# A change to a kernel

A Trainium2 kernel in raw Bass. Each change is traced through the code before it is run; then its result is given, and at the end why.

## The inputs

The reference program's inputs, by name, type and shape:

~~~text
L0_attn_a_x: float32 [16, 512, 128]
L0_attn_a_W_in: float32 [128, 512]
L0_attn_a_conv_w: float32 [4, 1, 256]
L0_attn_a_conv_b: float32 [256]
L0_attn_a_W_x: float32 [256, 96]
L0_attn_a_W_dt: float32 [64, 256]
L0_attn_a_b_dt: float32 [256]
L0_attn_a_A_log: float32 [256, 16]
L0_attn_a_D: float32 [256]
L0_attn_a_W_out: float32 [256, 128]
L0_attn_b_Wq: float32 [256, 128]
L0_attn_b_Wk: float32 [256, 128]
L0_attn_b_Wv: float32 [512, 128]
L0_attn_b_Wa: float32 [8, 128]
L0_attn_b_A_log: float32 [8]
L0_attn_b_dt_bias: float32 [8]
L0_attn_b_q_conv_w: float32 [256, 1, 4]
L0_attn_b_k_conv_w: float32 [256, 1, 4]
L0_attn_b_v_conv_w: float32 [512, 1, 4]
L0_attn_b_Wg: float32 [512, 128]
L0_attn_b_Wo: float32 [128, 512]
L0_attn_b_o_norm_w: float32 [64]
L0_ffn_gamma1: float32 [128]
L0_ffn_Wq: float32 [128, 128]
L0_ffn_bq: float32 [128]
L0_ffn_Wdown: float32 [128, 64]
L0_ffn_bdown: float32 [64]
L0_ffn_Wup: float32 [64, 256]
L0_ffn_bup: float32 [256]
L0_ffn_Wo: float32 [128, 128]
L0_ffn_bo: float32 [128]
L0_ffn_gamma2: float32 [128]
L0_ffn_Wg: float32 [128, 8]
L0_ffn_bg: float32 [8]
L0_ffn_We: float32 [8, 128, 128]
~~~

## The kernel

This version passes the check below. Parts that the changes do not touch are left out, as marked.

~~~python
import concourse.bass as bass
from concourse import mybir
from contextlib import ExitStack, contextmanager
F32 = mybir.dt.float32
BF16 = mybir.dt.bfloat16
ALU = mybir.AluOpType
ACT = mybir.ActivationFunctionType
AXX = mybir.AxisListType.X
P = 128
B = 16
T = 512
DM = 128
NT = T // P
LN_EPS = 1e-5
CH = 256
CT = CH // P
ST = 16
RK = 64
TAPS = 4
PAD = TAPS - 1
# ... lines 21 to 23 left out
EX = 8
RMS_EPS = 1e-6
RH = 8
RN = 32
RV = 64
HH = 2
J = RH // HH
# ... lines 31 to 38 left out
class Batch:
    def __init__(self, i, c):
        self.i, self.c, self.slot = i, c, c % 2
    def index(self):
        return self.i * 2 + self.c
    def count(self, per=1, k=None):
        return self.i * (2 * per) + self.c * per + (per if k is None else k)
    def slot_count(self, per):
        return self.i * per + (self.c // 2 + 1) * per
    def near(self, d):
        return Batch(self.i, self.c + d)
class Chain:
    def __init__(self, eng, sem, per=0):
        self.eng, self.sem, self.per, self.i, self.n = eng, sem, per, 0, 0
    def round(self, i):
        self.i, self.n = i, 0
    def __call__(self, ins):
        self.n += 1
        ins.then_inc(self.sem, 1)
        self.eng.wait_ge(self.sem, self.i.count(self.per, self.n) if isinstance(self.i, Batch) else self.i * self.per + self.n)
    def end(self):
        assert self.n == self.per, self.n
def alloc(nc, ctx, tag=""):
    def sb(name, shape, dt=F32):
        return ctx.enter_context(nc.sbuf_tensor(tag + name, shape, dt))
    def sem(name):
        return nc.alloc_semaphore(tag + name)
# ... lines 66 to 70 left out
def bc(ap, *shape):
    return ap.broadcast_to(list(shape))
# ... lines 73 to 76 left out
    for tb in range(NT):
        last = nc.vector.bn_stats(stats[:, tb, :], src[:, tb, :])
    link(last)
    nc.vector.memset(stats[:, NT, :], 0.0)
    for tb in range(NT):
        last = nc.vector.bn_aggr(mv[:, tb, :], stats[:, tb, :])
    link(last)
def power(pool, dst, src, exponent):
    return pool.tensor_tensor(dst, src, exponent, ALU.pow)
def normalise(nc, src, dst, mv, rstd):
    for tb in range(NT):
        last = nc.vector.tensor_scalar(dst[:, tb, :], src[:, tb, :], mv[:, tb, 0:1], rstd[:, tb:tb + 1],
                                       ALU.subtract, ALU.mult)
    return last
def rows(x, b):
    return x[b].rearrange("(n p) d -> p n d", p=P)
def state_space(nc, x_in, x_out, w):
    RA, RB, RS, RP, RC = 4, 3, 4, 4, 3
    NK = ST * CT
    with layer_scope(nc) as ctx:
        sb, sem = alloc(nc, ctx)
# ... lines 98 to 109 left out
        ident = sb("ss_ident", [P, P])
        pick = sb("ss_pick", [96, 2 * ST, P], BF16)
        xt = sb("ss_xt", [P, NT, DM])
        xn = sb("ss_xn", [P, NT, DM])
# ... lines 114 to 118 left out
        minus_half = sb("ss_minus_half", [P, NT])
        zT = sb("ss_zT", [P, PAD + T])
# ... lines 121 to 123 left out
        eg = sb("ss_eg", [P, CT, T])
# ... lines 125 to 138 left out
        ps = ctx.enter_context(nc.psum_tensor("ss_ps", [P, 8, 512], F32))
        weights_in, ident_ready, taps_ready = sem("ss_weights_in"), sem("ss_ident_ready"), sem("ss_taps_ready")
        a_exp, pool_step, dve_step = sem("ss_a_exp"), sem("ss_pool_step"), sem("ss_dve_step")
        x_loaded, z_ready, zT_ps, zT_ready = sem("ss_x_loaded"), sem("ss_z_ready"), sem("ss_zT_ps"), sem("ss_zT_ready")
        h_ps, gate_ps, u_ready, eh_ready = sem("ss_h_ps"), sem("ss_gate_ps"), sem("ss_u_ready"), sem("ss_eh_ready")
        eg_ready, h_ready, gate_ready = sem("ss_eg_ready"), sem("ss_h_ready"), sem("ss_gate_ready")
# ... lines 145 to 149 left out
        yT_ready, out_ps, xn_ready, stored = sem("ss_yT_ready"), sem("ss_out_ps"), sem("ss_xn_ready"), sem("ss_stored")
# ... lines 151 to 193 left out
        def _(act):
            act.wait_ge(weights_in, NW * 16)
            act.activation(a_neg[:, :, :], a_log[:, :, :], ACT.Exp).then_inc(a_exp, 1)
            with act.Fori(0, B) as i:
# ... lines 198 to 210 left out
                for n in range(ST):
                    for ct in range(CT):
# ... lines 213 to 215 left out
                        act.activation(dA[:, k % RA, :], dt[:, ct, :], ACT.Exp,
                                       scale=a_neg[:, ct, n:n + 1]).then_inc(dA_ready, 1)
# ... lines 218 to 361 left out
def pipelined(eng, body):
    first = Batch(0, 0)
    body(None, None, first)
    body(None, first, first.near(1))
    with eng.Fori(0, B // 2 - 1) as i:
        for c in (1, 2):
            n = Batch(i, c)
            body(n.near(-1), n, n.near(1))
    last = Batch(0, B - 1)
    body(last.near(-1), last, None)
    body(last, None, None)
def feed_forward(nc, tag, x_in, x_out, w):
# ... lines 374 to 376 left out
    with layer_scope(nc) as ctx:
        sb, sem = alloc(nc, ctx, tag)
        ident = sb("ident", [P, P])
        wq, wdown = sb("wq", [P, DM]), sb("wdown", [P, LAT])
        wup = sb("wup", [LAT, 2 * DM])
        wo, wg, we = sb("wo", [P, DM]), sb("wg", [P, EX]), sb("we", [P, EX, DM])
        g1, g2, bdown = sb("g1", [P, 1]), sb("g2", [P, 1]), sb("bdown", [LAT, 1])
        b_q, b_up, bo, bg = sb("b_q", [P, DM]), sb("b_up", [P, 2 * DM]), sb("bo", [P, DM]), sb("bg", [P, EX])
        minus_half = sb("minus_half", [P, NT])
        xt, xc, z, zb = sb("xt", [P, 2, NT, DM]), sb("xc", [P, 2, NT, DM]), sb("z", [P, NT, DM]), sb("zb", [P, 2, NT, DM])
# ... lines 387 to 397 left out
        mix, comb, xn = sb("mix", [P, 2, EX, DM]), sb("comb", [P, NT, DM]), sb("xn", [P, NT, DM])
        ps = ctx.enter_context(nc.psum_tensor(tag + "ps", [P, 8, 512], F32))
        weights_in, pool_step, consts_ready = sem("weights_in"), sem("pool_step"), sem("consts_ready")
# ... lines 401 to 405 left out
        qk_ready, s_ps, s_ready, p_ready, pv_ready = sem("qk_ready"), sem("s_ps"), sem("s_ready"), sem("p_ready"), sem("pv_ready")
        o_done, attn_ready, attnT_ps, attnT_ready = sem("o_done"), sem("attn_ready"), sem("attnT_ps"), sem("attnT_ready")
        wo_ps, ms2_ready, r2_ready, xr_ready = sem("wo_ps"), sem("ms2_ready"), sem("r2_ready"), sem("xr_ready")
        h2_ready, h2T_ps, h2T_ready, lg_ps, lg_ready, eg_ready = sem("h2_ready"), sem("h2T_ps"), sem("h2T_ready"), sem("lg_ps"), sem("lg_ready"), sem("eg_ready")
        gates_ready, ex_ps, mixed, summed, xn_ready, stored = sem("gates_ready"), sem("ex_ps"), sem("mixed"), sem("summed"), sem("xn_ready"), sem("stored")
# ... lines 411 to 448 left out
        def _(pool):
# ... lines 450 to 465 left out
            def body(post, mid, pre):
                if pre:
                    pool.wait_ge(var_ready, pre.count())
                    power(pool, rstd[:, :], var[:, :], minus_half[:, :]).then_inc(rstd_ready, 1)
                if post:
                    pool.wait_ge(ms2_ready, post.count())
                    power(pool, r2[:, :], ms2[:, :], minus_half[:, :]).then_inc(r2_ready, 1)
                if pre:
                    pool.wait_ge(ms_ready, pre.count())
                    power(pool, r1[:, :], ms[:, :], minus_half[:, :]).then_inc(r1_ready, 1)
                if mid:
                    values(mid, 0)
                if pre:
                    pool.wait_ge(z_ready, pre.count())
                    pool.wait_ge(r1_ready, pre.count())
                    pool.tensor_tensor(hn[:, :, :], z[:, :, :], bc(r1[:, :].unsqueeze(2), P, NT, DM),
                                       ALU.mult).then_inc(h_ready, 1)
                if mid:
                    values(mid, 1)
                if post:
                    pool.wait_ge(xc_ready, post.count())
                    pool.tensor_tensor(xr[:, :, :], x1[:, :, :], xc[:, post.slot, :, :], ALU.add).then_inc(xr_ready, 1)
                if pre:
                    pool.tensor_tensor(zb[:, pre.slot, :, :], z[:, :, :], bc(bo[:, :].unsqueeze(1), P, NT, DM),
                                       ALU.add).then_inc(zb_ready, 1)
                if mid:
                    values(mid, 2)
                    values(mid, 3)
            pipelined(pool, body)
        @block.scalar
        def _(act):
# ... lines 497 to 500 left out
            def body(post, mid, pre):
                if post:
                    act.wait_ge(attnT_ps, post.count())
                    act.activation(attnT[:, :], ps[:, TURN, :], ACT.Copy).then_inc(attnT_ready, 1)
                if mid:
                    exponentials(mid, 0)
                    exponentials(mid, 1)
                if post:
                    act.wait_ge(h2T_ps, post.count())
                    act.activation(h2T[:, :], ps[:, TURN, :], ACT.Copy, scale=g2[:, :]).then_inc(h2T_ready, 1)
                    act.wait_ge(lg_ready, post.count())
                    act.activation(lg[:, :, :], lg[:, :, :], ACT.Exp).then_inc(eg_ready, 1)
                if mid:
                    exponentials(mid, 2)
                if pre:
                    act.wait_ge(hT_ps, pre.count())
                    act.activation(hT[:, :], ps[:, KV0, :], ACT.Copy, scale=g1[:, :]).then_inc(hT_ready, 1)
                    if post:
                        act.wait_ge(xr_ready, post.count())
                    act.wait_ge(x_loaded[pre.slot], pre.slot_count(16))
                    act.activation(xc[:, pre.slot, :, :], xt[:, pre.slot, :, :], ACT.Copy).then_inc(xc_ready, 1)
                    act.wait_ge(qd_ps, pre.count())
                    act.activation(down[:, :], ps[0:LAT, KV0 + 1, :], ACT.Identity, bias=bdown[:, :]).then_inc(down_ready, 1)
                if mid:
                    exponentials(mid, 3)
                if post:
                    act.wait_ge(gates_ready, post.count())
                    for tb in range(NT):
                        if tb >= 2:
                            act.wait_ge(summed, post.count(NT, tb - 1))
                        for half in range(2):
                            act.wait_ge(ex_ps, post.count(2 * NT, 2 * tb + half + 1))
                            for e in range(half * HE, (half + 1) * HE):
                                last = act.activation(mix[:, tb % 2, e, :],
                                                      ps[:, EX0 + half, (e % HE) * DM:(e % HE + 1) * DM],
                                                      ACT.Copy, scale=lg[:, tb, e:e + 1])
                            last.then_inc(mixed, 1)
            pipelined(act, body)
        @block.vector
        def _(dve):
# ... lines 541 to 608 left out
            def scaled(n):
                dve.wait_ge(r2_ready, n.count())
                nc.vector.tensor_tensor(h2[:, :, :], x1[:, :, :], bc(r2[:, :].unsqueeze(2), P, NT, DM),
                                        ALU.mult).then_inc(h2_ready, 1)
# ... lines 613 to 619 left out
            def gates(n):
                dve.wait_ge(eg_ready, n.count())
                post_link(nc.vector.tensor_reduce(out=gsum[:, :], in_=lg[:, :, :], op=ALU.add, axis=AXX))
                post_link(nc.vector.reciprocal(gsum[:, :], gsum[:, :]))
                nc.vector.tensor_tensor(lg[:, :, :], lg[:, :, :], bc(gsum[:, :].unsqueeze(2), P, NT, EX),
                                        ALU.mult).then_inc(gates_ready, 1)
            def experts(n, tb):
                dve.wait_ge(mixed, n.count(2 * NT, 2 * tb + 2))
                nc.vector.tensor_reduce(out=comb[:, tb, :], in_=mix[:, tb % 2, :, :].rearrange("p e f -> p f e"),
                                        op=ALU.add, axis=AXX).then_inc(summed, 1)
                if tb == NT - 1:
                    dve.wait_ge(summed, n.count(NT))
                    dve.wait_ge(xr_ready, n.count())
                    dve.wait_ge(stored, n.count(16))
                    nc.vector.tensor_tensor(xn[:, :, :], xr[:, :, :], comb[:, :, :], ALU.add).then_inc(xn_ready, 1)
                    post_link.end()
            def body(post, mid, pre):
                if mid:
                    scores(mid, 0)
                    scores(mid, 1)
                if pre:
                    statistics(pre)
                if mid:
                    less_maximum(mid, 0)
                if post:
                    attended(post)
                if mid:
                    scores(mid, 2)
                if pre:
                    normalised(pre, mid)
                if mid:
                    less_maximum(mid, 1)
                if post:
                    scaled(post)
                if mid:
                    weighted(mid, 0)
                    scores(mid, 3)
                if post:
                    logits(post)
                if mid:
                    less_maximum(mid, 2)
                    weighted(mid, 1)
                if post:
                    gates(post)
                if mid:
                    less_maximum(mid, 3)
                if pre:
                    projected(pre)
                if post:
                    experts(post, 0)
                if mid:
                    weighted(mid, 2)
                if post:
                    experts(post, 1)
                    experts(post, 2)
                if mid:
                    weighted(mid, 3)
                if post:
                    experts(post, 3)
            pipelined(dve, body)
        @block.tensor
        def _(pe):
            pe.wait_ge(weights_in, NW * 16)
            pe.wait_ge(consts_ready, 1)
            def scores(n, tb):
                pe.wait_ge(qk_ready, n.count(NT, tb + 1))
                if tb >= 2:
                    pe.wait_ge(s_ready, n.count(NT, tb - 1))
# ... lines 688 to 695 left out
            def body(post, mid, pre):
# ... lines 697 to 703 left out
                if post:
# ... lines 705 to 708 left out
                    last.then_inc(wo_ps, 1)
# ... lines 710 to 722 left out
                if pre:
                    pe.wait_ge(h_ready, pre.count())
# ... lines 725 to 727 left out
                    pe.wait_ge(hT_ready, pre.count())
# ... lines 729 to 733 left out
                    pe.wait_ge(down_ready, pre.count())
# ... lines 735 to 747 left out
def normalised_columns(nc, x_in, zt_d):
    with layer_scope(nc) as ctx:
        sb, sem = alloc(nc, ctx)
        ident, minus_half = sb("nz_ident", [P, P]), sb("nz_minus_half", [P, NT])
        xt, z, zT = sb("nz_xt", [P, 2, NT, DM]), sb("nz_z", [P, NT, DM]), sb("nz_zT", [P, 2, PAD + T])
        stats, mv = sb("nz_stats", [P, NT + 1, 6]), sb("nz_mv", [P, NT, 2])
        var, rstd = sb("nz_var", [P, NT]), sb("nz_rstd", [P, NT])
        ps = ctx.enter_context(nc.psum_tensor("nz_ps", [P, 2, 512], F32))
        pool_step, consts_ready, dve_step = sem("nz_pool_step"), sem("nz_consts_ready"), sem("nz_dve_step")
        x_loaded = [sem("nz_x_loaded0"), sem("nz_x_loaded1")]
        stored = [sem("nz_stored0"), sem("nz_stored1")]
# ... lines 759 to 762 left out
        def _(sp):
            for a in range(2):
                sp.dma_start(xt[:, a, :, :], rows(x_in, a)).then_inc(x_loaded[a], 16)
            with sp.Fori(0, B // 2 - 1) as i:
                for a in range(2):
                    sp.wait_ge(z_ready, i * 2 + a + 1)
                    sp.dma_start(xt[:, a, :, :], rows(x_in, i * 2 + 2 + a)).then_inc(x_loaded[a], 16)
        @block.gpsimd
        def _(pool):
# ... lines 772 to 775 left out
            pool.memset(minus_half[:, :], -0.5).then_inc(consts_ready, 1)
            pool.wait_ge(consts_ready, 1)
            with pool.Fori(0, B) as i:
                pool.wait_ge(var_ready, i + 1)
                power(pool, rstd[:, :], var[:, :], minus_half[:, :]).then_inc(rstd_ready, 1)
        @block.vector
        def _(dve):
            link = Chain(dve, dve_step, 4)
            with dve.Fori(0, B // 2) as i:
                link.round(i)
                for a in range(2):
                    dve.wait_ge(x_loaded[a], i * 16 + 16)
                    norm_statistics(nc, link, xt[:, a, :, :], stats, mv)
                    nc.vector.tensor_scalar(var[:, :], mv[:, :, 1], LN_EPS, None, ALU.add).then_inc(var_ready, 1)
                    dve.wait_ge(rstd_ready, i * 2 + a + 1)
                    dve.wait_ge(zT_ps, i * 2 + a)
                    normalise(nc, xt[:, a, :, :], z, mv, rstd).then_inc(z_ready, 1)
# ... lines 793 to 804 left out
        def _(act):
            act.wait_ge(consts_ready, 1)
            with act.Fori(0, B // 2) as i:
                for a in range(2):
                    act.wait_ge(zT_ps, i * 2 + a + 1)
                    act.wait_ge(stored[a], i * 16)
                    act.activation(zT[:, a, PAD:PAD + T], ps[:, 0, :], ACT.Copy).then_inc(zT_ready, 1)
                    act.wait_ge(zT_ready, i * 2 + a + 1)
                    act.dma_start(zt_d[:, i * 2 + a, :], zT[:, a, :]).then_inc(stored[a], 16)
            for a in range(2):
                act.wait_ge(stored[a], B // 2 * 16)
def projections(nc, zt_d, k_d, q_d, d_d, v_d, w):
    NP = T // PCH
    KD, VD = RH * RN, RH * RV
    VT = P // B
    NV = PCH // VT
    with layer_scope(nc) as ctx:
        sb, sem = alloc(nc, ctx)
# ... lines 823 to 836 left out
        ps = ctx.enter_context(nc.psum_tensor("pr_ps", [P, 8, 512], F32))
        weights_in, pool_step, consts_ready, a_ready, taps_ready = sem("pr_weights_in"), sem("pr_pool_step"), sem("pr_consts_ready"), sem("pr_a_ready"), sem("pr_taps_ready")
        dve_step = sem("pr_dve_step")
# ... lines 840 to 842 left out
        v_ps, v_exp, v_ready, stored = sem("pr_v_ps"), sem("pr_v_exp"), sem("pr_v_ready"), sem("pr_stored")
# ... lines 844 to 847 left out
        def _(sp):
            for dst, src in ((wq[:, :], w["Wq"]), (wk[:, :], w["Wk"]), (wv[:, :], w["Wv"]), (wa[:, :], w["Wa"])):
                sp.dma_start(dst, src).then_inc(weights_in, 16)
            for dst, src, n in ((cq, w["q_conv_w"], KD), (ck, w["k_conv_w"], KD), (cv, w["v_conv_w"], VD)):
                sp.dma_start(dst[:, :, :], bc(src.unsqueeze(0), P, TAPS, n)).then_inc(weights_in, 16)
            for j in range(J):
                sp.dma_start(a_log[RN * j:RN * (j + 1), :], bc(w["A_log"][j:j + 1, :], RN, HH)).then_inc(weights_in, 16)
                sp.dma_start(dt_b[RN * j:RN * (j + 1), :], bc(w["dt_bias"][j:j + 1, :], RN, HH)).then_inc(weights_in, 16)
            with sp.Fori(0, NP) as i:
                sp.wait_ge(z_ready, i)
                sp.dma_start(zb[:, :, :], zt_d[:, :, bass.ds(i * PCH, PAD + PCH)]).then_inc(z_in, 16)
                sp.wait_ge(d_ready, i + 1)
                for c in range(2):
                    sp.dma_start(d_d[i * 2 + c], dec[:, c, :, :, :].rearrange("p h b t -> p (h b t)")).then_inc(stored, 16)
                sp.wait_ge(kq_ready, i * 4 + 4)
                for c in range(2):
                    for a, dst in enumerate((q_d, k_d)):
                        sp.dma_start(dst[i * 2 + c], kq[:, a, c, :, :, :].rearrange("p h b t -> p (h b t)")).then_inc(stored, 16)
                sp.wait_ge(v_ready, i * NV + NV)
                for m in range(NV):
                    for h in range(HH):
                        sp.dma_start(v_d[h, bass.ds(i * PCH + m * VT, VT)].rearrange("t (b j) v -> (t b) (j v)", j=J),
                                     vv[:, m, h * J * RV:(h + 1) * J * RV]).then_inc(stored, 16)
            sp.wait_ge(stored, NP * NST * 16)
            for dst in (k_d, q_d, d_d):
                sp.dma_start(dst[2 * NP:2 * NP + 2], dst[0:2]).then_inc(stored, 16)
            sp.dma_start(v_d[:, T:T + PCH], v_d[:, 0:PCH]).then_inc(stored, 16)
            sp.wait_ge(stored, (NP * NST + 4) * 16)
        @block.gpsimd
        def _(pool):
# ... lines 878 to 882 left out
            pool.affine_select(out=blocks, in_=blocks, compare_op=ALU.is_ge, fill=0.0, base=RN - 1,
                               pattern=[[RN, J], [0, RN]], channel_multiplier=-1).then_inc(consts_ready, 1)
        @block.scalar
        def _(act):
            act.wait_ge(weights_in, NW * 16)
            act.activation(a_exp[:, :], a_log[:, :], ACT.Exp).then_inc(a_ready, 1)
            act.wait_ge(a_ready, 1)
            with act.Fori(0, NP) as i:
                act.wait_ge(z_in, i * 16 + 16)
                act.wait_ge(v_ps, i * NV)
                act.activation(zc[:, :].rearrange("p (t b) -> p b t", b=B), zb[:, :, :], ACT.Copy).then_inc(z_ready, 1)
                act.wait_ge(kq_ps, i + 1)
                act.activation(ex[:, :, :], ps[:, 0:4, :], ACT.Exp, scale=-1.0).then_inc(kq_exp, 1)
                act.wait_ge(du_ready, i + 1)
                act.activation(de[:, :, :], de[:, :, :], ACT.Exp, scale=-1.0).then_inc(de_ready, 1)
                for m in range(NV):
                    act.wait_ge(v_ps, i * NV + m + 1)
                    act.activation(ve[:, m, :], ps[:, 6 + m % 2, :], ACT.Exp, scale=-1.0).then_inc(v_exp, 1)
                act.wait_ge(kq_silu, i + 1)
                act.activation(sq[:, :, :], act_kq[:, :, :], ACT.Square).then_inc(kq_sq, 1)
# ... lines 903 to 905 left out
                act.wait_ge(stored, i * NST * 16)
                for h in range(HH):
                    last = act.activation(dec[:, :, h, :, :].rearrange("p c b t -> p c t b"),
                                          du[:, h, :].rearrange("p (c t b) -> p c t b", b=B, c=2), ACT.Exp,
                                          scale=-1.0)
# ... lines 911 to 914 left out
        def _(dve):
            dve.wait_ge(weights_in, NW * 16)
            for c, m, n in ((cq, wq, KD), (ck, wk, KD), (cv, wv, VD)):
                nc.vector.tensor_tensor(c[:, :, :], c[:, :, :], bc(m[:, :].unsqueeze(1), P, TAPS, n), ALU.mult)
            nc.vector.tensor_copy(wa_rep[:, :, :, :], bc(wa[:, :].rearrange("p (h j) -> p h j", h=HH).unsqueeze(3), P, HH, J, RN)).then_inc(taps_ready, 1)
# ... lines 920 to 922 left out
            with dve.Fori(0, NP) as i:
# ... lines 924 to 928 left out
                nc.vector.scalar_tensor_tensor(out=de[:, :, :], in0=du[:, :, :], scalar=-1.0, in1=du[:, :, :],
                                               op0=ALU.mult, op1=ALU.max).then_inc(du_ready, 1)
# ... lines 931 to 933 left out
                nc.vector.tensor_tensor(act_kq[:, :, :], act_kq[:, :, :], ps[:, 0:4, :], ALU.mult).then_inc(kq_silu, 1)
                for m in range(NV):
# ... lines 936 to 938 left out
                    if m == 0:
                        dve.wait_ge(stored, i * NST * 16)
                    nc.vector.tensor_tensor(vv[:, m, :], ve[:, m, :], ps[:, 6 + m % 2, :], ALU.mult).then_inc(v_ready, 1)
# ... lines 942 to 951 left out
                for a in range(2):
                    for h in range(HH):
                        def by_chunk(t):
                            return t[:, a * HH + h, :].rearrange("p (c t b) -> p c t b", b=B, c=2)
                        nc.vector.tensor_tensor(kq[:, a, :, h, :, :].rearrange("p c b t -> p c t b"),
                                                by_chunk(act_kq), by_chunk(sq), ALU.mult).then_inc(kq_ready, 1)
# ... lines 958 to 960 left out
        def _(pe):
            pe.wait_ge(taps_ready, 1)
            pe.wait_ge(consts_ready, 1)
            pe.wait_ge(weights_in, NW * 16)
            with pe.Fori(0, NP) as i:
# ... lines 966 to 972 left out
                for h in range(HH):
                    last = nc.tensor.matmul(ps[:, 4 + h, :], wa_rep[:, h, :, :].rearrange("p j n -> p (j n)"),
                                            zc[:, PAD * B:(PAD + PCH) * B], start=True, stop=True)
# ... lines 976 to 987 left out
def recurrence(nc, k_d, q_d, d_d, v_d, sq_d):
    SR = 2 * TCH
    NB = SR // BLK
    LD = 16 * (3 + HH)
    with layer_scope(nc) as ctx:
        sb, sem = alloc(nc, ctx)
        kc, qc, dc = sb("rc_kc", [P, 2, G, TCH]), sb("rc_qc", [P, 2, G, TCH]), sb("rc_dc", [P, 2, G, TCH])
        vc = sb("rc_vc", [P, 2, TCH, RV])
        kb, qb = sb("rc_kb", [P, 2, BLK, P]), sb("rc_qb", [P, 2, BLK, P])
        kt = sb("rc_kt", [P, 2, GRP, NC, P])
        state = sb("rc_state", [P, 2, G * RV])
        faded, arg = sb("rc_faded", [P, G * RV]), sb("rc_arg", [P, G * RV])
        delta = sb("rc_delta", [P, 2, CW])
        ring = sb("rc_ring", [P, 2, BLK, CW])
        ident = sb("rc_ident", [P, P])
        neg_head, one_head = sb("rc_neg_head", [P, J]), sb("rc_one_head", [P, J])
        own4, neg_own = sb("rc_own4", [P, NC, CG]), sb("rc_neg_own", [P, CG])
        ps = ctx.enter_context(nc.psum_tensor("rc_ps", [P, 8, 512], F32))
# ... lines 1006 to 1018 left out
        def _(sp):
            def load(par, chunk, t0):
                for dst, src in ((kc, k_d), (qc, q_d), (dc, d_d)):
                    sp.dma_start(dst[:, par, :, :].rearrange("p g t -> p (g t)"), src[chunk]).then_inc(chunk_in[par], 16)
                for h in range(HH):
                    sp.dma_start(vc[h * B * J:(h + 1) * B * J, par, :, :],
# ... lines 1025 to 1027 left out
            with sp.Fori(0, T // SR) as i:
                for blk in range(NB):
                    sp.wait_ge(q_copied, i * SR + (blk + 1) * BLK)
                    for c in range(NC):
                        for g in range(CG):
                            p0 = 32 * c + J * g
                            sp.dma_start(sq_d[p0:p0 + J, bass.ds(i * SR + blk * BLK, BLK), :],
                                         ring[p0:p0 + J, blk % 2, :, g * RV:(g + 1) * RV]).then_inc(ring_out[blk % 2], 16)
# ... lines 1036 to 1043 left out
        def _(pool):
            link = Chain(pool, pool_step)
            link(pool.memset(ident[:, :], 0.0))
            diagonal(pool, link, ident[:, :], 0, [[-1, P]])
            for m, value in ((neg_head, -1.0), (one_head, 1.0)):
                link(pool.memset(m[:, :], value))
                link(pool.affine_select(out=m[:, :], in_=m[:, :], compare_op=ALU.is_ge, fill=0.0, base=0,
                                        pattern=[[-RN, J]], channel_multiplier=1))
                link(pool.affine_select(out=m[:, :], in_=m[:, :], compare_op=ALU.is_ge, fill=0.0, base=RN - 1,
                                        pattern=[[RN, J]], channel_multiplier=-1))
            link(pool.memset(own4[:, :, :], -1.0))
            link(pool.affine_select(out=own4[:, :, :], in_=own4[:, :, :], compare_op=ALU.is_ge, fill=0.0, base=0,
                                    pattern=[[-32, NC], [-J, CG]], channel_multiplier=1))
            link(pool.affine_select(out=own4[:, :, :], in_=own4[:, :, :], compare_op=ALU.is_ge, fill=0.0, base=J - 1,
                                    pattern=[[32, NC], [J, CG]], channel_multiplier=-1))
            pool.memset(kt[:, :, :, :, :], 0.0).then_inc(consts_ready, 1)
            with pool.Fori(0, T // SR) as i:
                for s in range(SR):
# ... lines 1062 to 1064 left out
                    for c in range(NC):
                        pool.wait_ge(state_ready, i * SR * NC + NC * s + c + 1)
                        pool.tensor_tensor(faded[:, cols(c)].rearrange("p (g v) -> p g v", v=RV),
                                           state[:, (s + 1) % 2, cols(c)].rearrange("p (g v) -> p g v", v=RV),
                                           bc(dc[:, par, c * CG:(c + 1) * CG, s % TCH].unsqueeze(2), P, CG, RV),
                                           ALU.mult).then_inc(faded_ready, 1)
        @block.vector
        def _(dve):
            dve.wait_ge(consts_ready, 1)
            nc.vector.tensor_reduce(out=neg_own[:, :], in_=own4[:, :, :].rearrange("p c g -> p g c"), op=ALU.add,
                                    axis=AXX).then_inc(own_ready, 1)
# ... lines 1076 to 1078 left out
            def build(dst, slot, src, half, par, head, done):
                nc.vector.tensor_tensor(
                    dst[:, slot, :, :].rearrange("p t (g j) -> p t g j", j=J),
                    bc(src[:, par, :, half * BLK:(half + 1) * BLK].rearrange("p g t -> p t g").unsqueeze(3), P, BLK, G, J),
                    bc(head[:, :].unsqueeze(1).unsqueeze(1), P, BLK, G, J), ALU.mult).then_inc(done, 1)
# ... lines 1084 to 1086 left out
            with dve.Fori(0, T // SR) as i:
                for s in range(SR):
                    dve.wait_ge(r_ps, i * SR + s + 1)
                    nc.vector.tensor_tensor(delta[:, s % 2, :].rearrange("p (g v) -> p g v", v=RV),
                                            ps[:, RB + s % 2, :].rearrange("p (g v) -> p g v", v=RV),
                                            bc(neg_own[:, :].unsqueeze(2), P, CG, RV), ALU.mult).then_inc(delta_ready, 1)
                    for c in range(NC):
                        dve.wait_ge(up_ps, i * SR * NC + NC * s + c + 1)
                        dve.wait_ge(faded_ready, i * SR * NC + NC * s + c + 1)
                        nc.vector.tensor_tensor(arg[:, cols(c)], faded[:, cols(c)], ps[:, c, :],
                                                ALU.add).then_inc(arg_ready, 1)
# ... lines 1098 to 1107 left out
        def _(act):
            def copy_turned(slot, c0, n):
                for c in range(c0, c0 + n):
                    act.activation(kt[32 * c:32 * c + 32, slot, :, c, :],
                                   ps[32 * c:32 * c + 32, TB, :].rearrange("p (t m) -> p t m", t=GRP),
                                   ACT.Copy).then_inc(kt_copied, 1)
            def copy_answer(i, s):
# ... lines 1115 to 1117 left out
                act.activation(ring[:, s // BLK % 2, s % BLK, :], ps[:, QB, :], ACT.Copy).then_inc(q_copied, 1)
# ... lines 1119 to 1121 left out
            with act.Fori(0, T // SR) as i:
# ... lines 1123 to 1138 left out
        def _(pe):
            def place_values(bank, par, t):
                for c in range(NC):
                    last = nc.tensor.matmul(ps[32 * c:32 * c + 32, bank, :].rearrange("p (g v) -> p g v", v=RV),
                                            ident[:, 32 * c:32 * c + 32], bc(vc[:, par, t, :].unsqueeze(1), P, CG, RV),
                                            start=True, stop=False, skip_group_check=True)
            def turn_keys(slot, first):
                for t in range(GRP):
                    last = nc.tensor.transpose(ps[:, TB, t * P:(t + 1) * P], kb[:, slot, first + t, :], ident[:, :])
# ... lines 1148 to 1161 left out
            with pe.Fori(0, T // SR) as i:
# ... lines 1163 to 1179 left out
                    for c in range(NC):
                        nc.tensor.matmul(ps[:, c, :], kt[:, grp % 2, s % GRP, c, :], delta[:, s % 2, :],
                                         start=True, stop=True).then_inc(up_ps, 1)
                    if s % GRP == 0:
                        n = grp + 1
                        if n % 2 == 0:
                            pe.wait_ge(k_built, i * NB + n // 2 + 1)
                        turn_keys(n // 2 % 2, (n % 2) * GRP)
                    if (s + 1) % TCH == 0:
                        par = (s + 1) // TCH % 2
                        pe.wait_ge(chunk_in[par], i * LD + (2 * LD if par == 0 else LD))
                    place_values(RB + (s + 1) % 2, (s + 1) // TCH % 2, (s + 1) % TCH)
                answer(i, SR - 1)
# ... lines 1193 to 1231 stand in the diff
            link(pool.memset(ident[:, :], 0.0))
# ... lines 1233 to 1308 stand in the diff
    def layer(prefix):
        return {name[len(prefix):]: ap for name, ap in ins.items() if name.startswith(prefix)}
    x1, x2, x3 = (scratch(f"x{n}", [B, T, DM]) for n in (1, 2, 3))
    zt_d = scratch("zt_d", [P, B, PAD + T])
    chunks = T // TCH + 2
    k_d, q_d, d_d = (scratch(n, [chunks, P, G * TCH]) for n in ("k_d", "q_d", "d_d"))
    v_d = scratch("v_d", [HH, T + 2 * TCH, B * J, RV])
    sq_d = scratch("sq_d", [P, T, RV])
    a, b, f = layer("L0_attn_a_"), layer("L0_attn_b_"), layer("L0_ffn_")
    state_space(nc, a["x"], x1, a)
    feed_forward(nc, "f1_", x1, x2, f)
    normalised_columns(nc, x2, zt_d)
    projections(nc, zt_d, k_d, q_d, d_d, v_d, b)
    recurrence(nc, k_d, q_d, d_d, v_d, sq_d)
    outputs(nc, x2, x3, zt_d, sq_d, b)
    feed_forward(nc, "f2_", x3, out, f)
def kernel(**inputs):
    import numpy as _np
    import concourse.bacc as _bacc
# ... lines 1328 to 1334 stand in the diff
    nc = _bacc.Bacc("TRN2", target_bir_lowering=False, num_devices=1)
    arrays, ins = {}, {}
    for name, value in inputs.items():
        a = _np.asarray(value)
        if name in column:
# ... lines 1340 to 1346 stand in the diff
        elif name in taps:
            a = a[:, 0, :].T
        elif name in by_half:
            a = a.reshape(2, 4).T
        a = _np.ascontiguousarray(a)
        arrays[f"in_{name}"] = a
        ins[name] = nc.dram_tensor(f"in_{name}", a.shape, _mybir.dt.from_np(a.dtype), kind="ExternalInput").ap()
    out = nc.dram_tensor("out_x", (16, 512, 128), _mybir.dt.float32, kind="ExternalOutput").ap()
    hybrid(nc, ins, out)
    r = _run(nc, [arrays], core_ids=[0])
    return r.results[0]["out_x"]
~~~

## The check

Each version is built for the chip and then run in the instruction-level simulator with its race detector on. The run must end, and the outputs must be finite and agree with the reference within bounds. A version can fail by a data race, a semaphore race, a deadlock, NaN or inf, wrong values, a read of memory that it has not written, or a refusal by the build. The simulator fills memory that was never written with NaN and refuses most reads of bytes that still belong to an earlier tile.

## Change 1, to the kernel above

~~~diff
--- before.py
+++ after.py
@@ -1193,39 +1193,49 @@
 def outputs(nc, x_in, x_out, zt_d, sq_d, w):
     VD = RH * RV
     NVT = VD // P
+    OT, WO = 4, 6
     with layer_scope(nc) as ctx:
         sb, sem = alloc(nc, ctx)
         ident, minus_half = sb("po_ident", [P, P]), sb("po_minus_half", [P, NT, RH])
-        wg, wo, onorm = sb("po_wg", [P, VD]), sb("po_wo", [P, NVT, DM]), sb("po_onorm", [P, RV])
-        xt, xn, zT = sb("po_xt", [P, NT, DM]), sb("po_xn", [P, NT, DM]), sb("po_zT", [P, T])
-        s = sb("po_s", [P, NT, VD])
-        e, eg, o, o2 = sb("po_e", [P, NT, VD]), sb("po_eg", [P, NT, VD]), sb("po_o", [P, NT, VD]), sb("po_o2", [P, NT, VD])
+        wg, wo, onorm = sb("po_wg", [P, VD]), sb("po_wo", [P, NVT, DM]), sb("po_onorm", [P, 1])
+        xt, xn, zT = sb("po_xt", [P, NT, DM]), sb("po_xn", [P, NT, DM]), sb("po_zT", [P, 2, T])
+        s, e, o2 = sb("po_s", [P, 2, NT, VD]), sb("po_e", [P, NT, VD]), sb("po_o2", [P, NT, VD])
+        o, eg, y = sb("po_o", [P, NT, VD]), sb("po_eg", [P, NT, VD]), sb("po_y", [P, 2, NT, VD])
         ssum, rms = sb("po_ssum", [P, NT, RH]), sb("po_rms", [P, NT, RH])
         oT = sb("po_oT", [P, 2, VD])
         ps = ctx.enter_context(nc.psum_tensor("po_ps", [P, 8, 512], F32))
         weights_in, pool_step, consts_ready, dve_step = sem("po_weights_in"), sem("po_pool_step"), sem("po_consts_ready"), sem("po_dve_step")
-        loaded, g_ps, eg_ready, es_ready = sem("po_loaded"), sem("po_g_ps"), sem("po_eg_ready"), sem("po_es_ready")
-        o_ready, sq_ready, ss_ready, rms_ready, y_ready = sem("po_o_ready"), sem("po_sq_ready"), sem("po_ss_ready"), sem("po_rms_ready"), sem("po_y_ready")
+        loaded = [sem("po_loaded0"), sem("po_loaded1")]
+        xt_loaded, wo_ready = sem("po_xt_loaded"), sem("po_wo_ready")
+        g_ps, eg_ready, s_ready, sq_ready = sem("po_g_ps"), sem("po_eg_ready"), sem("po_s_ready"), sem("po_sq_ready")
+        o_ready, o2_ready, oe_ready, ss_ready, rms_ready, y_ready = sem("po_o_ready"), sem("po_o2_ready"), sem("po_oe_ready"), sem("po_ss_ready"), sem("po_rms_ready"), sem("po_y_ready")
         oT_ps, oT_ready, wo_ps, xn_ready, stored = sem("po_oT_ps"), sem("po_oT_ready"), sem("po_wo_ps"), sem("po_xn_ready"), sem("po_stored")
         block = ctx.enter_context(nc.Block())
-        NL = 2 + NT * HH
+        NL = 1 + NT * HH
         sq_v = sq_d.rearrange("(h b j) t v -> b h t j v", h=HH, j=J)
         @block.sync
         def _(sp):
             for dst, src in ((wg[:, :], w["Wg"]), (wo[:, :, :], w["Wo"].rearrange("(c p) n -> p c n", p=P)),
-                             (onorm[:, :], bc(w["o_norm_w"], P, RV))):
+                             (onorm[0:RV, :], w["o_norm_w"]), (onorm[RV:P, :], w["o_norm_w"])):
                 sp.dma_start(dst, src).then_inc(weights_in, 16)
-            with sp.Fori(0, B) as i:
-                sp.wait_ge(xn_ready, i)
-                sp.dma_start(xt[:, :, :], rows(x_in, i)).then_inc(loaded, 16)
-                sp.dma_start(zT[:, :], zt_d[:, i, PAD:PAD + T]).then_inc(loaded, 16)
-                for tb in range(NT):
-                    for h in range(HH):
-                        sp.dma_start(s[:, tb, h * J * RV:(h + 1) * J * RV].rearrange("p (j v) -> p j v", j=J),
-                                     sq_v[i, h, tb * P:(tb + 1) * P]).then_inc(loaded, 16)
-                sp.wait_ge(xn_ready, i + 1)
-                sp.dma_start(rows(x_out, i), xn[:, :, :]).then_inc(stored, 16)
-            sp.wait_ge(stored, B * 16)
+            sp.sem_inc(stored, 16)
+            def body(post, mid, pre):
+                if pre:
+                    if post:
+                        sp.wait_ge(o_ready, post.count())
+                        sp.wait_ge(g_ps, post.count())
+                    sp.dma_start(zT[:, pre.slot, :], zt_d[:, pre.index(), PAD:PAD + T]).then_inc(loaded[pre.slot], 16)
+                    for tb in range(NT):
+                        for h in range(HH):
+                            sp.dma_start(s[:, pre.slot, tb, h * J * RV:(h + 1) * J * RV].rearrange("p (j v) -> p j v", j=J),
+                                         sq_v[pre.index(), h, tb * P:(tb + 1) * P]).then_inc(loaded[pre.slot], 16)
+                if post:
+                    sp.wait_ge(xn_ready, post.count())
+                    sp.dma_start(rows(x_out, post.index()), xn[:, :, :]).then_inc(stored, 16)
+                if mid:
+                    sp.dma_start(xt[:, :, :], rows(x_in, mid.index())).then_inc(xt_loaded, 16)
+            pipelined(sp, body)
+            sp.wait_ge(stored, B * 16 + 16)
         @block.gpsimd
         def _(pool):
             link = Chain(pool, pool_step)
@@ -1233,76 +1243,89 @@
             diagonal(pool, link, ident[:, :], 0, [[-1, P]])
             pool.memset(minus_half[:, :, :], -0.5).then_inc(consts_ready, 1)
             pool.wait_ge(consts_ready, 1)
-            with pool.Fori(0, B) as i:
-                pool.wait_ge(ss_ready, i + 1)
-                power(pool, rms[:, :, :], ssum[:, :, :], minus_half[:, :, :]).then_inc(rms_ready, 1)
+            def body(post, mid, pre):
+                if mid:
+                    pool.wait_ge(ss_ready, mid.count())
+                    power(pool, rms[:, :, :], ssum[:, :, :], minus_half[:, :, :]).then_inc(rms_ready, 1)
+                    pool.wait_ge(rms_ready, mid.count())
+                    pool.wait_ge(oe_ready, mid.count())
+                    pool.tensor_tensor(y[:, mid.slot, :, :].rearrange("p n (h v) -> p (n h) v", v=RV),
+                                       o[:, :, :].rearrange("p n (h v) -> p (n h) v", v=RV),
+                                       bc(rms[:, :, :].rearrange("p n h -> p (n h)").unsqueeze(2), P, NT * RH, RV),
+                                       ALU.mult).then_inc(y_ready, 1)
+            pipelined(pool, body)
         @block.scalar
         def _(act):
-            with act.Fori(0, B) as i:
-                act.wait_ge(loaded, (i * NL + NL) * 16)
-                act.activation(e[:, :, :], s[:, :, :], ACT.Exp, scale=-1.0).then_inc(es_ready, 1)
-                act.wait_ge(g_ps, i + 1)
-                act.activation(eg[:, :, :], ps[:, 0:NT, :], ACT.Exp, scale=-1.0).then_inc(eg_ready, 1)
-                act.wait_ge(o_ready, i + 1)
-                act.activation(o2[:, :, :], o[:, :, :], ACT.Square).then_inc(sq_ready, 1)
-                for tb in range(NT):
-                    act.wait_ge(oT_ps, i * NT + tb + 1)
-                    act.activation(oT[:, tb % 2, :], ps[:, 4 + tb % 2, :], ACT.Copy).then_inc(oT_ready, 1)
+            def body(post, mid, pre):
+                if mid:
+                    act.wait_ge(loaded[mid.slot], mid.slot_count(NL * 16))
+                    act.activation(e[:, :, :], s[:, mid.slot, :, :], ACT.Sigmoid).then_inc(s_ready, 1)
+                    act.activation(s[:, mid.slot, :, :], s[:, mid.slot, :, :], ACT.Square).then_inc(sq_ready, 1)
+                    act.wait_ge(g_ps, mid.count())
+                    if post:
+                        act.wait_ge(oe_ready, post.count())
+                    act.activation(eg[:, :, :], ps[:, 0:NT, :], ACT.Sigmoid).then_inc(eg_ready, 1)
+                    act.wait_ge(o_ready, mid.count())
+                    act.activation(o2[:, :, :], o[:, :, :], ACT.Square).then_inc(o2_ready, 1)
+                if post:
+                    for tb in range(NT):
+                        act.wait_ge(oT_ps, post.count(NT, tb + 1))
+                        act.activation(oT[:, tb % 2, :], ps[:, OT + tb % 2, :], ACT.Copy).then_inc(oT_ready, 1)
+            pipelined(act, body)
         @block.vector
         def _(dve):
-            dve.wait_ge(weights_in, 3 * 16)
-            link = Chain(dve, dve_step, 8)
-            with dve.Fori(0, B) as i:
-                link.round(i)
-                dve.wait_ge(es_ready, i + 1)
-                link(nc.vector.tensor_scalar(e[:, :, :], e[:, :, :], 1.0, None, ALU.add))
-                link(nc.vector.reciprocal(e[:, :, :], e[:, :, :]))
-                link(nc.vector.tensor_tensor(o[:, :, :], s[:, :, :], s[:, :, :], ALU.mult))
-                nc.vector.tensor_tensor(o[:, :, :], o[:, :, :], e[:, :, :], ALU.mult).then_inc(o_ready, 1)
-                dve.wait_ge(eg_ready, i + 1)
-                link(nc.vector.tensor_scalar(eg[:, :, :], eg[:, :, :], 1.0, None, ALU.add))
-                link(nc.vector.reciprocal(eg[:, :, :], eg[:, :, :]))
-                link(nc.vector.tensor_tensor(eg[:, :, :].rearrange("p n (h v) -> p (n h) v", v=RV),
-                                             eg[:, :, :].rearrange("p n (h v) -> p (n h) v", v=RV),
-                                             bc(onorm[:, :].unsqueeze(1), P, NT * RH, RV), ALU.mult))
-                dve.wait_ge(sq_ready, i + 1)
-                link(nc.vector.tensor_reduce(out=ssum[:, :, :], in_=o2[:, :, :].rearrange("p n (h v) -> p n h v", v=RV),
-                                             op=ALU.add, axis=AXX))
-                nc.vector.tensor_scalar(ssum[:, :, :], ssum[:, :, :], 1.0 / RV, 1e-5, ALU.mult, ALU.add).then_inc(ss_ready, 1)
-                dve.wait_ge(o_ready, i + 1)
-                link(nc.vector.tensor_tensor(eg[:, :, :], eg[:, :, :], o[:, :, :], ALU.mult))
-                dve.wait_ge(rms_ready, i + 1)
-                nc.vector.tensor_tensor(o[:, :, :].rearrange("p n (h v) -> p (n h) v", v=RV),
-                                        eg[:, :, :].rearrange("p n (h v) -> p (n h) v", v=RV),
-                                        bc(rms[:, :, :].rearrange("p n h -> p (n h)").unsqueeze(2), P, NT * RH, RV),
-                                        ALU.mult).then_inc(y_ready, 1)
-                dve.wait_ge(wo_ps, i + 1)
-                dve.wait_ge(stored, i * 16)
-                nc.vector.tensor_tensor(xn[:, :, :], ps[:, 6, :].rearrange("p (n d) -> p n d", n=NT), xt[:, :, :],
-                                        ALU.add).then_inc(xn_ready, 1)
-                link.end()
+            dve.wait_ge(weights_in, 4 * 16)
+            nc.vector.tensor_tensor(wo[:, :, :], wo[:, :, :], bc(onorm[:, :].unsqueeze(2), P, NVT, DM),
+                                    ALU.mult).then_inc(wo_ready, 1)
+            link = Chain(dve, dve_step, 1)
+            def body(post, mid, pre):
+                if mid:
+                    link.round(mid)
+                    dve.wait_ge(sq_ready, mid.count())
+                    if post:
+                        dve.wait_ge(y_ready, post.count())
+                    nc.vector.tensor_tensor(o[:, :, :], s[:, mid.slot, :, :], e[:, :, :], ALU.mult).then_inc(o_ready, 1)
+                    dve.wait_ge(o2_ready, mid.count())
+                    link(nc.vector.tensor_reduce(out=ssum[:, :, :], in_=o2[:, :, :].rearrange("p n (h v) -> p n h v", v=RV),
+                                                 op=ALU.add, axis=AXX))
+                    nc.vector.tensor_scalar(ssum[:, :, :], ssum[:, :, :], 1.0 / RV, 1e-5, ALU.mult, ALU.add).then_inc(ss_ready, 1)
+                    dve.wait_ge(eg_ready, mid.count())
+                    nc.vector.tensor_tensor(o[:, :, :], o[:, :, :], eg[:, :, :], ALU.mult).then_inc(oe_ready, 1)
+                    link.end()
+                if post:
+                    dve.wait_ge(wo_ps, post.count())
+                    dve.wait_ge(xt_loaded, post.count(16))
+                    dve.wait_ge(stored, post.count(16))
+                    nc.vector.tensor_tensor(xn[:, :, :], ps[:, WO, :].rearrange("p (n d) -> p n d", n=NT), xt[:, :, :],
+                                            ALU.add).then_inc(xn_ready, 1)
+            pipelined(dve, body)
         @block.tensor
         def _(pe):
-            pe.wait_ge(weights_in, 3 * 16)
+            pe.wait_ge(wo_ready, 1)
             pe.wait_ge(consts_ready, 1)
-            with pe.Fori(0, B) as i:
-                pe.wait_ge(loaded, (i * NL + NL) * 16)
-                pe.wait_ge(eg_ready, i)
-                for tb in range(NT):
-                    last = nc.tensor.matmul(ps[:, tb, :], zT[:, tb * P:(tb + 1) * P], wg[:, :], start=True, stop=True)
-                last.then_inc(g_ps, 1)
-                pe.wait_ge(y_ready, i + 1)
-                for tb in range(NT):
-                    if tb >= 2:
-                        pe.wait_ge(oT_ready, i * NT + tb - 1)
-                    for c in range(NVT):
-                        last = nc.tensor.transpose(ps[:, 4 + tb % 2, c * P:(c + 1) * P], o[:, tb, c * P:(c + 1) * P], ident[:, :])
-                    last.then_inc(oT_ps, 1)
-                    pe.wait_ge(oT_ready, i * NT + tb + 1)
-                    for c in range(NVT):
-                        last = nc.tensor.matmul(ps[:, 6, tb * P:(tb + 1) * P], oT[:, tb % 2, c * P:(c + 1) * P],
-                                                wo[:, c, :], start=(c == 0), stop=(c == NVT - 1))
-                last.then_inc(wo_ps, 1)
+            def body(post, mid, pre):
+                if mid:
+                    pe.wait_ge(loaded[mid.slot], mid.slot_count(NL * 16))
+                    if post:
+                        pe.wait_ge(eg_ready, post.count())
+                    for tb in range(NT):
+                        last = nc.tensor.matmul(ps[:, tb, :], zT[:, mid.slot, tb * P:(tb + 1) * P], wg[:, :], start=True, stop=True)
+                    last.then_inc(g_ps, 1)
+                if post:
+                    pe.wait_ge(y_ready, post.count())
+                    for tb in range(NT):
+                        if tb >= 2:
+                            pe.wait_ge(oT_ready, post.count(NT, tb - 1))
+                        for c in range(NVT):
+                            last = nc.tensor.transpose(ps[:, OT + tb % 2, c * P:(c + 1) * P],
+                                                       y[:, post.slot, tb, c * P:(c + 1) * P], ident[:, :])
+                        last.then_inc(oT_ps, 1)
+                        pe.wait_ge(oT_ready, post.count(NT, tb + 1))
+                        for c in range(NVT):
+                            last = nc.tensor.matmul(ps[:, WO, tb * P:(tb + 1) * P], oT[:, tb % 2, c * P:(c + 1) * P],
+                                                    wo[:, c, :], start=(c == 0), stop=(c == NVT - 1))
+                    last.then_inc(wo_ps, 1)
+            pipelined(pe, body)
 def hybrid(nc, ins, out):
     def scratch(name, shape):
         return nc.dram_tensor(name, shape, F32).ap()
@@ -1328,7 +1351,7 @@
     from concourse import mybir as _mybir
     from concourse.bass_utils import run_bass_kernel_spmd as _run
     column = {"L0_attn_a_conv_b", "L0_attn_a_b_dt", "L0_attn_a_D", "L0_ffn_gamma1", "L0_ffn_gamma2"}
-    row = {"L0_ffn_bq", "L0_ffn_bup", "L0_ffn_bo", "L0_ffn_bg", "L0_attn_b_o_norm_w"}
+    row = {"L0_ffn_bq", "L0_ffn_bup", "L0_ffn_bo", "L0_ffn_bg"}
     turned = {"L0_attn_b_" + n for n in ("Wq", "Wk", "Wv", "Wa", "Wg", "Wo")}
     taps = {"L0_attn_b_" + n for n in ("q_conv_w", "k_conv_w", "v_conv_w")}
     by_half = {"L0_attn_b_A_log", "L0_attn_b_dt_bias"}
@@ -1340,7 +1363,7 @@
             a = a.reshape(-1, 128).T
         elif name in row:
             a = a.reshape(1, -1)
-        elif name == "L0_ffn_bdown":
+        elif name in ("L0_ffn_bdown", "L0_attn_b_o_norm_w"):
             a = a.reshape(-1, 1)
         elif name in turned:
             a = a.T
~~~

### Trace

1. The hunks in order.
   - `outputs` head: `OT, WO = 4, 6`. `onorm` becomes [P,1], `zT` and `s` get two slots, `y` with two slots is new, and `e`, `eg`, `o`, `o2` keep one.
   - Semaphores: `loaded` becomes a pair. `xt_loaded`, `wo_ready`, `s_ready`, `o2_ready` and `oe_ready` are new, and `NL` goes from 10 to 9.
   - Sync: four weight DMAs, `sem_inc(stored, 16)`, and a pipelined body.
   - Pool: `rms`, then the product into `y`. Scalar: Sigmoid into `e` and `eg`, Square of `s` in place, `o2`, and the `oT` copies.
   - Vector: `wo` scaled by `onorm`, `o`, `ssum`, `o*eg`, and `xn` for `post`. Tensor: gate matmuls for `mid` in banks 0-3; transposes in 4/5 and output matmuls in 6 for `post`.
   - Host: `o_norm_w` moves from row to column shape.

2. Trips. `pipelined` makes (-,-,0), (-,0,1), then for i=0..6 (0,1,2), (1,2,3) up to (13,14,15), then (14,15,-) and (15,-,-). `slot_count(144)` for batch 2 (i=0, c=2) is 288. Batch 14 (i=6, c=2) gives 6·144+288 = 1152 = 8·144, the eighth load of slot 0. `Batch(0,15)` has slot 1 and gives (7+1)·144 = 1152. The counts close.

3. Arithmetic. The old `o` was s·s/(1+exp(-s)) and the new one is s²·sigmoid(s), so they agree. `ssum` still comes from `o` squared, before the gate. `onorm` depends on v only. Feature c·128+p has v = p mod 64, which matches the two half loads `onorm[0:RV]` and `onorm[RV:P]`. Scaling rows of `wo` gives the same product. The host column [64,1] fits both destinations. Four DMAs match `weights_in, 4 * 16`, and PE's `wo_ready` wait inherits the arrival of `wg`.

4. Input slots. Can the load of batch 2 land on batch 0 while it is read? SP waits `o_ready` 1 and `g_ps` 1. `o_ready` 1 follows DVE's read of `s`, which waited for `sq_ready` 1. Sigmoid precedes Square in the ACT queue, which the Trainium skill's TensorE page calls strict FIFO. `g_ps` 1 covers `zT`. Nine DMAs share `loaded[a]`, but only the full multiple of 144 is waited on, and the next group in that slot starts after both consumers passed. No partial count can satisfy a wait.
   Square writes `s` right behind Sigmoid's read of it. This is a same-engine write after read of the same elements in the same order. A later elementwise stream does not overtake the earlier one in a FIFO. The detector's treatment of that pair is not visible.

5. Single buffers in a middle trip, mid=2.
   - `e`: ACT waited `o_ready` 2 in the previous trip, before this Sigmoid; closed.
   - `eg` and `o2`: `oe_ready` 2 is waited before both writes. It lies behind DVE's reduce and gate product of batch 1.
   - `o`: DVE waits `y_ready` 2, so Pool has read batch 1. ACT's read is covered by `o2_ready`.
   - The in-place `o*eg` follows `o2_ready`, which itself follows `o_ready`, so the same-engine read after write has a wait.
   - `ssum` and `rms` are both covered by `y_ready` 2. The Pool product waits for `rms_ready`.
   - `y[0]` for batch 2: PE read batch 0 before `wo_ps` 1. DVE waited that before `oe_ready` 3, which Pool waits for.

6. PSUM banks 0-5. The gate matmuls of batch 2 wait `eg_ready` 2, after ACT read batch 1. Bank 4 is reused at tb=2 after `oT_ready` reaches post·4+1. The next batch starts after all four copies were waited for. The `oT` slot for tb=2 is overwritten after the transpose of tb=2, which PE completes after the matmuls of tb=0.

7. `xn`, `xt` and `stored`. The initial 16 lets batch 0 pass. Store 0 is issued after `xn_ready` 1, which follows the wait for 16, so the two kinds of increment are ordered. For batch n, DVE waits 16(n+1), which means store n-1 has landed. `xt` for `mid` is loaded after `xn_ready` for `post`. The final wait 16·16+16 = 272 equals the increments.

8. Bank 6. DVE reads `ps[:, WO, :]` for `post` at the end of its body, yet PE has no wait on `xn_ready`. What stops PE from writing the next batch's output first?
   Middle case: the write for batch 1 against DVE's `xn` of batch 0. In (0,1,2) DVE issues `oe_ready` 2 before `xn` 0, so `y_ready` 2 gives no protection. PE's first bank-6 matmul for batch 1 also waits `oT_ready` 5. ACT makes that copy in (1,2,3), after its `mid` part waited `o_ready` 3. DVE produces `o_ready` 3 in its next body, after `xn` 0 in its FIFO. The middle trips close indirectly.

9. Last trip, (15,-,-). ACT has no `mid`, so the `o_ready` gate is absent. PE waits `y_ready` 16, transposes, waits `oT_ready` 61, and writes `ps[:, WO, 0:128]` with start=True.
   - `y_ready` 16 needs `rms_ready` 16 and `oe_ready` 16. DVE issues the latter in (14,15,-) before it reaches `dve.wait_ge(wo_ps, post.count())` for batch 14.
   - `oT_ready` 61 is ACT's copy after `oT_ps` 61 only. ACT's last DVE wait is `o_ready` 16, which DVE issued after `xn` 13, not after `xn` 14.
   - DVE's `xn` 14 waits `wo_ps` 15, `xt_loaded` 240 and `stored` 240, then reads all 512 columns of bank 6.
   Could SP order the pair? It waits `xn_ready` 15 and then stores, but PE waits on nothing from SP after the loads of batch 15, which SP issued before `xn_ready` 14. No path leads from DVE's read for batch 14 to PE's write for batch 15.

10. Consequence. After `wo_ps` 15, PE needs four transposes and one ACT copy before it writes bank 6. DVE may start at once or be held by store 13 or the `xt` load. Timing may often separate them, but no semaphore does. The Trainium skill's PSUM page says an unguarded TensorE write beside a VectorE access to the same bank and quadrant collides, and asks for a semaphore guard by bank.

11. Deadlock. In (0,1,2) DVE reaches `xn` 0 after `oe_ready` 2, which needs ACT's `eg` of batch 1. ACT next makes the copies for batch 0, PE raises `wo_ps` 1, and `xt` 0 was requested in (-,0,1). No cycle appears. The 8 KiB tiles grow from five to eight, far below the SBUF limit.

12. Weighing. Counts, values, slots and middle trips hold. The one fault is bank 6 between `xn` of batch 14 and the output matmuls of batch 15, where the drain of the pipeline drops the indirect ordering. The missing order exists on every schedule, though actual overlap depends on timing. The forecast is that the race detector reports a data race in PSUM.

Verdict before the run: it fails with a data race (chance of passing: 23 in 100).

### Result

The version failed with a data race.

~~~text
PsumBankConflict: PSUM bank conflict (core 0): PE WRITE(po_ps) and the earlier DVE READ(po_ps) both use PSUM bank 6, partitions 0-31, and nothing orders them: the earlier instruction is DVE instruction #6224 and engine PE is only synchronized with DVE instructions through #6223.
Prior Instruction I-8104 : DVE TensorTensor wait:S[po_stored]>=240 out=[dt.float32@po_xn_set:[[512, 128], [1, 512]]] in=[dt.float32@po_ps_set+3072:[[4096, 128], [1, 512]], dt.float32@po_xt_set:[[512, 128], [1, 512]]] op=AluOpType.add  update:S[po_xn_ready]++1
Current Instruction I-8296 :  PE Matmult wait:S[po_oT_ready]>=61 out=[dt.float32@po_ps_set+3072:[[4096, 128], [1, 128]]] in=[dt.float32@po_wo_set:[[512, 128], [1, 128]], dt.float32@po_oT_set:[[1024, 128], [1, 128]]] start_tensor_calc=True stop_tensor_calc=False tile_size=(128, 128) tile_position=(0, 0) 
~~~

## Trying a fix

Step 9 found it: I-8104 is `xn` for batch 14 (`po_stored` 240), and I-8296 is batch 15's first output matmul (`po_oT_ready` 61), both in bank 6. PE must wait for the previous batch's `xn_ready` before writing that bank.

~~~diff
--- before.py
+++ after.py
@@ -1314,4 +1314,5 @@
                 if post:
                     pe.wait_ge(y_ready, post.count())
+                    pe.wait_ge(xn_ready, post.count(k=0))
                     for tb in range(NT):
                         if tb >= 2:
~~~

`post.count(k=0)` is 0 for batch 0 and 15 for batch 15, so each output group follows the previous read of bank 6. The next `xn_ready` increment needs `wo_ps` from behind this wait, so no semaphore race follows. The awaited `xn` needs only earlier PE work, an older store and its `xt` load, so no cycle appears. What remains is a fault in the last trip or in wrong values that the first stop hid. Chance of passing: 89 in 100.

The patched version passed the check.

The run confirms that the new wait orders bank 6 and completes without deadlock; the patched version was not run on a chip. It cures the fault. "PE must wait" is too strong: an order through ACT's copy would serve too. Standing before the transposes, the wait gives up their overlap with the previous `xn`, although they write only banks 4 and 5. It could stand just before the `ps[:, WO, ...]` matmuls.

## Why change 1 failed

The deciding rule, in the message and the Trainium skill's PSUM page, is that engines sharing a bank and quadrant need an order between them. Before the change DVE itself raised `y_ready`, after the previous `xn`, so PE's wait on it covered the read. By that page a real overlap raises `PSUM_COLLISION` and corrupts reads. A late read would also see batch 15's sums. The chip's result can be wrong, depending on timing (not run).

The trace in hindsight. The forecast of a data race in PSUM was right, and step 9 decided it. Step 8 correctly showed why middle trips are ordered: `oT_ready` 5 sits behind `o_ready` 3, which DVE raises after `xn` 0.

The doubt left in step 4, the in-place Square behind Sigmoid, is settled for the checker: the patched version keeps both lines and passes. The absence of a deadlock in step 11 is borne out too, since the same waits complete there beside the added one. No verdict rested on left-out lines.

To carry over. When a serial loop becomes a software pipeline with a single buffer shared by successive batches, such as the PSUM bank here, trace the reader-to-next-writer order separately in the drain trips, because an ordering borrowed from another stage's wait can disappear when that stage is absent.
